# A change to a kernel

A Trainium2 kernel in Tile for eight cores. Each change is traced through the code before it is run; then its result is given, and at the end why.

## The kernel

This version passes the check below. Lines that stand in the diff are not repeated here, as marked.

~~~python
# ... lines 1 to 12 stand in the diff
    return {"x": (("core_a", "core_b", "hbm"), None, None, None)}
# ... lines 14 to 20 stand in the diff
            c[32 * j + r, 128 + 64 + r] = 1
            c[32 * j + r, 384:420] = mask[r]
        for r in range(4):
            c[32 * j + r, 256 + 32 + r] = 1
            c[32 * j + r, 256 + 96 + r] = 1
            c[32 * j + r, 420:456] = mask[32 + r]
    return c.astype(ml_dtypes.bfloat16)
def kernel(tc, ins, outs):
    nc = tc.nc
    V, S, G, T, Y = nc.vector, nc.scalar, nc.gpsimd, nc.tensor, nc.sync
    x, Wt = ins["x"], ins["L0_tok_W"]
    Wa, ba, Wo, bo = ins["L0_attn_W_attn"], ins["L0_attn_b_attn"], ins["L0_attn_W_o"], ins["L0_attn_b_o"]
    rw, w1, b1, w2, b2 = (ins["L0_ffn_" + k] for k in ("router_w", "w1", "b1", "w2", "b2"))
    out = outs[0]
# ... lines 35 to 315 stand in the diff
~~~

## The check

Each version is built for the chip and then run in the instruction-level simulator with its race detector on. The run must end, and the outputs must be finite and agree with the reference within bounds. A version can fail by a data race, a semaphore race, a deadlock, NaN or inf, wrong values, a read of memory that it has not written, or a refusal by the build. The simulator fills memory that was never written with NaN and refuses most reads of bytes that still belong to an earlier tile. Tile gives a tile its slot at its first write; tiles of one tag take their slots in the order in which the code first writes them, while other ready work may be reordered; a deadlock over slots is found when the kernel is built.

## Change 1, to the kernel above

~~~diff
--- before.py
+++ after.py
@@ -1,12 +1,13 @@
 import numpy as np
 import ml_dtypes
 from concourse import mybir, bass
+from concourse.replica_groups import get_cc_xor_peer_info
 BF = mybir.dt.bfloat16
 F32 = mybir.dt.float32
 AF = mybir.ActivationFunctionType
 ALU = mybir.AluOpType
 AX = mybir.AxisListType
-NT = 288
+NH = 144
 NEG = -30000.0
 EPS = 1e-5
 def input_shard_spec():
@@ -14,7 +15,8 @@
 def _consts():
     c = np.zeros((128, 456), np.float32)
     c[:, 0:128] = np.eye(128)
-    mask = np.triu(np.full((36, 36), NEG, np.float32), 1)
+    pos = np.arange(36)
+    mask = np.where(pos[None, :] > pos[:, None], NEG, 0.0)
     for j in range(4):
         for r in range(32):
             c[32 * j + r, 128 + r] = 1
@@ -35,281 +37,354 @@
     cdram = nc.inline_tensor(_consts())
     with (
         tc.sbuf_pool(name="sb", bufs=1) as sb,
-        tc.sbuf_pool(name="hp", bufs=2) as hp,
-        tc.psum_pool(name="ps", bufs=6) as ps,
+        tc.sbuf_pool(name="hp", bufs=3) as hp,
+        tc.psum_pool(name="ps", bufs=2) as ps,
+        tc.psum_pool(name="pd", bufs=2) as pd,
         tc.psum_pool(name="pacc", bufs=1) as pacc,
     ):
         def bank(name, dt=F32):
             return ps.tile([128, 512 if dt == F32 else 1024], dt, name=name, tag="bank")
-        xs = sb.tile([128, 4, 6, 96], BF, name="xs")
-        wt = sb.tile([128, 16, 192], BF, name="wt")
+        def dbank(name, dt=F32):
+            return pd.tile([128, 2, 512 if dt == F32 else 1024], dt, name=name, tag="dbank")
+        xs = sb.tile([72, 2, 16, 6, 16], BF, name="xs")
+        xg = sb.tile([72, 2, 2, 6, 8, 16], BF, name="xg")
+        wt = sb.tile([128, 2, 3, 192], BF, name="wt")
         cst = sb.tile([128, 456], BF, name="cst")
         wa = sb.tile([96, 6, 192], BF, name="wa")
         wo = sb.tile([96, 2, 192], BF, name="wo")
         rwt = sb.tile([8, 192], BF, name="rwt")
-        V.memset(xs[:], 0.0)
-        V.memset(wt[:], 0.0)
+        xd = x.rearrange("(hf b) c (gy py) w -> hf (b c gy) (py w)", hf=2, py=16)
         for hf in range(2):
-            for c in range(3):
-                eng = (Y, S)[hf]
-                for b in range(4):
-                    eng.dma_start(
-                        out=xs[64 * hf + 16 * c:64 * hf + 16 * c + 16, b],
-                        in_=x[4 * hf + b, c].rearrange("(gy py) w -> py gy w", py=16))
-        for hf in range(2):
-            for c in range(3):
-                Y.dma_start(
-                    out=wt[64 * hf + 16 * c:64 * hf + 16 * c + 16],
-                    in_=Wt.rearrange("(py px c) e -> c py px e", py=16, px=16)[c])
+            Y.dma_start(out=xs[:, hf].rearrange("p a b c -> p (a b c)"), in_=xd[hf])
         S.dma_start(out=cst[:], in_=cdram[:, :])
-        S.dma_start(out=wa[:], in_=Wa.rearrange("(k p) i -> p k i", p=96))
-        S.dma_start(out=wo[:], in_=Wo.rearrange("(k p) i -> p k i", p=96))
-        S.dma_start(out=rwt[:], in_=rw[:, :])
-        ident = cst[:, 0:128]
-        WAT = sb.tile([97, 2, 3, 12, 32], BF, name="WAT")
+        S.dma_start(out=wt[:].rearrange("p h c e -> p h (c e)"),
+                    in_=Wt.rearrange("(h p c) e -> p h (c e)", h=2, c=3))
+        G.dma_start(out=wa[:], in_=Wa.rearrange("(k p) i -> p k i", p=96))
+        WAT = sb.tile([97, 2, 2, 12, 32], BF, name="WAT")
         WVT = sb.tile([97, 2, 192], BF, name="WVT")
         WOT = sb.tile([97, 2, 192], BF, name="WOT")
         RT = sb.tile([96, 2, 8], BF, name="RT")
         V.memset(WAT[:], 0.0)
-        Y.dma_start(out=WAT[96:97, 1, 0:2, :, 0:16],
+        G.dma_start(out=WAT[96:97, 1, :, :, 0:16],
                     in_=ba[0:384].rearrange("(o t h d) -> o t h d", o=1, t=2, h=12))
-        Y.dma_start(out=WVT[96:97, 1, :], in_=ba[384:576].rearrange("(o d) -> o d", o=1))
-        Y.dma_start(out=WOT[96:97, 1, :], in_=bo.rearrange("(o d) -> o d", o=1))
-        w1s = sb.tile([97, 2, 8, 768], BF, name="w1s")
+        G.dma_start(out=WVT[96:97, 1, :], in_=ba[384:576].rearrange("(o d) -> o d", o=1))
+        G.dma_start(out=wo[:], in_=Wo.rearrange("(k p) i -> p k i", p=96))
+        G.dma_start(out=WOT[96:97, 1, :], in_=bo.rearrange("(o d) -> o d", o=1))
+        G.dma_start(out=rwt[:], in_=rw[:, :])
+        w1s = sb.tile([97, 2, 8, 128, 6], BF, name="w1s")
         w2s = sb.tile([128, 8, 6, 192], BF, name="w2s")
         b2s = sb.tile([8, 192], BF, name="b2s")
-        G.dma_start(out=w1s[96:97, 1], in_=b1.rearrange("(o e) f -> o e f", o=1))
         G.dma_start(out=b2s[:], in_=b2[:, :])
+        G.dma_start(out=w1s[96:97, 1].rearrange("o e p k -> o e (p k)"), in_=b1.rearrange("(o e) f -> o e f", o=1))
         for e in range(8):
-            G.dma_start(out=w1s[0:96, :, e, :], in_=w1[e].rearrange("(k p) f -> p k f", p=96))
-            G.dma_start(out=w2s[:, e], in_=w2[e].rearrange("(k p) c -> p k c", p=128))
-        for k in range(2):
-            pt = bank("pwa", BF)
-            for r in range(6):
-                T.transpose(pt[0:96, r * 96:(r + 1) * 96], wa[:, r, k * 96:(k + 1) * 96], ident[0:96, 0:96])
-            S.copy(WAT[0:96, k, 0:2, :, 0:16], pt[0:96, 0:384].rearrange("p (t h d) -> p t h d", t=2, h=12))
-            S.copy(WVT[0:96, k, :], pt[0:96, 384:576])
-            pt = bank("pwo", BF)
-            for r in range(2):
-                T.transpose(pt[0:96, r * 96:(r + 1) * 96], wo[:, r, k * 96:(k + 1) * 96], ident[0:96, 0:96])
-            T.transpose(pt[0:96, 192:200], rwt[:, k * 96:(k + 1) * 96], ident[0:8, 0:8])
-            S.copy(WOT[0:96, k, :], pt[0:96, 0:192])
-            S.copy(RT[:, k, :], pt[0:96, 192:200])
-        h = sb.tile([72, 4, 192], F32, name="h")
-        hn = sb.tile([72, 4, 192], BF, name="hn")
-        hnT = sb.tile([97, 2, 288], BF, name="hnT")
-        V.memset(hnT[96:97, :, :], 1.0)
-        epsT = sb.tile([128, 1], F32, name="epsT")
-        V.memset(epsT[:], EPS)
-        def layernorm(src, dst, stats, mv, rstd):
-            for g in range(4):
-                V.bn_stats(out=stats[:, g, :], in_=src(g))
-                V.bn_aggr(out=mv[:, g, :], in_=stats[:, g, :])
-            S.activation(rstd[:], mv[:, :, 1], AF.Ln, bias=epsT[0:72, :])
-            S.activation(rstd[:], rstd[:], AF.Exp, scale=-0.5)
-            for g in range(4):
-                V.tensor_scalar(dst[:, g, :], src(g), mv[:, g, 0:1], rstd[:, g:g + 1], ALU.subtract, ALU.mult)
-        def to_T(src, dst):
-            for g in range(4):
-                pt = bank("ptr", BF)
+            Y.dma_start(out=w1s[0:96, :, e].rearrange("p k a b -> p k (a b)"),
+                        in_=w1[e].rearrange("(k p) f -> p k f", p=96))
+            Y.dma_start(out=w2s[:, e], in_=w2[e].rearrange("(p k) c -> p k c", k=6))
+        ident = cst[:, 0:128]
+        nhalf = sb.tile([128, 8], F32, name="nhalf")
+        G.memset(nhalf[:], -0.5)
+        P = sb.tile([128, 4, 12, 64], BF, name="P")
+        G.memset(P[:].bitcast(F32), 0.0)
+        S.preload_act_table(AF.Exp)
+        def weights_T():
+            for k in range(2):
+                pt = bank("pwa", BF)
+                for r in range(6):
+                    T.transpose(pt[0:96, r * 96:(r + 1) * 96], wa[:, r, k * 96:(k + 1) * 96], ident[0:96, 0:96])
+                S.copy(WAT[0:96, k, :, :, 0:16], pt[0:96, 0:384].rearrange("p (t h d) -> p t h d", t=2, h=12))
+                V.tensor_copy(WVT[0:96, k, :], pt[0:96, 384:576])
+        def weights_T2():
+            for k in range(2):
+                pt = bank("pwo", BF)
+                for r in range(2):
+                    T.transpose(pt[0:96, r * 96:(r + 1) * 96], wo[:, r, k * 96:(k + 1) * 96], ident[0:96, 0:96])
+                T.transpose(pt[0:96, 192:200], rwt[:, k * 96:(k + 1) * 96], ident[0:8, 0:8])
+                S.copy(WOT[0:96, k, :], pt[0:96, 0:192])
+                S.copy(RT[:, k, :], pt[0:96, 192:200])
+        H = [dict() for _ in range(2)]
+        for hf in range(2):
+            d = H[hf]
+            d["h"] = sb.tile([72, 2, 192], F32, name=f"h{hf}")
+            d["hnT"] = sb.tile([97, 2, NH + 32], BF, name=f"hnT{hf}")
+            d["yT"] = sb.tile([97, 2, NH], BF, name=f"yT{hf}")
+            d["hn2T"] = sb.tile([97, 2, NH], BF, name=f"hn2T{hf}")
+            d["Vs"] = sb.tile([128, 2, 12, 17], BF, name=f"Vs{hf}")
+            d["QT"] = sb.tile([128, 3 * NH + 32], BF, name=f"QT{hf}")
+            d["KT"] = sb.tile([128, 3 * NH], BF, name=f"KT{hf}")
+            d["h2"] = sb.tile([72, 2, 192], F32, name=f"h2{hf}")
+            d["h2T"] = sb.tile([96, 2, NH], BF, name=f"h2T{hf}")
+            d["xT"] = sb.tile([128, 2, 3, 4, 6, 6], BF, name=f"xT{hf}")
+            G.memset(d["hnT"][:], 0.0)
+            G.memset(d["hnT"][96:97], 1.0)
+            G.memset(d["yT"][96:97], 1.0)
+            G.memset(d["hn2T"][96:97], 1.0)
+            G.memset(d["Vs"][:], 1.0)
+            G.memset(d["QT"][:, 3 * NH:], 0.0)
+        def rstd_of(mv, name):
+            r = sb.tile([72, 2], F32, name=name)
+            G.tensor_scalar(r[:], mv[:, :, 1], EPS, None, ALU.add)
+            G.tensor_tensor(r[:], r[:], nhalf[0:72, 0:2], ALU.pow)
+            return r
+        def to_T(src, dst, name):
+            pt = bank(name, BF)
+            for k in range(2):
+                for g in range(2):
+                    T.transpose(pt[0:96, (2 * k + g) * 72:(2 * k + g + 1) * 72],
+                                src[:, g, k * 96:(k + 1) * 96], ident[0:72, 0:72])
+            S.copy(dst[0:96, :, 0:NH], pt[0:96, 0:2 * NH].rearrange("p (k t) -> p k t", k=2))
+        def embed_T(hf):
+            d = H[hf]
+            for ph in range(2):
+                (V.tensor_copy if ph == 0 else S.copy)(
+                    xg[:, hf, ph], xs[:, hf, 8 * ph:8 * ph + 8].rearrange("p a g b -> p g a b"))
+                pt = bank("pxt", BF)
+                for gx in range(6):
+                    T.transpose(pt[:, gx * 72:(gx + 1) * 72], xg[:, hf, ph, gx].rearrange("p a b -> p (a b)"), ident[0:72, 0:72])
+                for c in range(3):
+                    src = pt[:, 0:432].rearrange("p (gx b c gy) -> p c b gy gx", gx=6, b=4, c=3)[:, c]
+                    (V.tensor_copy if c != 1 else S.copy)(d["xT"][:, ph, c], src)
+        def embed(hf):
+            d = H[hf]
+            hn = sb.tile([72, 2, 192], BF, name=f"hn{hf}")
+            st = sb.tile([72, 2, 6], F32, name=f"st{hf}")
+            mv = sb.tile([72, 2, 2], F32, name=f"mv{hf}")
+            pe = bank("pe")
+            for g in range(2):
+                n = 0
+                for ph in range(2):
+                    for c in range(3):
+                        T.matmul(pe[0:72, g * 192:(g + 1) * 192],
+                                 lhsT=d["xT"][:, ph, c, 2 * g:2 * g + 2].rearrange("p b x y -> p (b x y)"),
+                                 rhs=wt[:, ph, c, :], start=(n == 0), stop=(n == 5))
+                        n += 1
+                S.copy(d["h"][:, g, :], pe[0:72, g * 192:(g + 1) * 192])
+                V.bn_stats(out=st[:, g, :], in_=pe[0:72, g * 192:(g + 1) * 192])
+                V.bn_aggr(out=mv[:, g, :], in_=st[:, g, :])
+            rs = rstd_of(mv, f"rs{hf}")
+            for g in range(2):
+                V.tensor_scalar(hn[:, g, :], d["h"][:, g, :], mv[:, g, 0:1], rs[:, g:g + 1], ALU.subtract, ALU.mult)
+            to_T(hn, d["hnT"], "phn")
+        def qkv(hf):
+            d = H[hf]
+            hnT = d["hnT"]
+            for t in range(2):
+                pq = bank("pq")
+                for c in range(3):
+                    for k in range(2):
+                        kk = 96 + k
+                        T.matmul(pq[:, c * NH:(c + 1) * NH],
+                                 lhsT=WAT[0:kk, k, t, 4 * c:4 * c + 4, :].rearrange("p h d -> p (h d)"),
+                                 rhs=hnT[0:kk, k, 0:NH], start=(k == 0), stop=(k == 1))
+                if t == 0:
+                    S.mul(d["QT"][:, 0:3 * NH], pq[:, 0:3 * NH], 0.25)
+                else:
+                    V.tensor_copy(d["KT"][:], pq[:, 0:3 * NH])
+            pv = bank("pv")
+            for p in range(2):
+                for i in range(2):
+                    img = 2 * p + i
+                    for k in range(2):
+                        kk = 96 + k
+                        T.matmul(pv[64 * p:64 * p + 64, i * 192:(i + 1) * 192],
+                                 lhsT=hnT[0:kk, k, img * 36:img * 36 + 64], rhs=WVT[0:kk, k, :],
+                                 start=(k == 0), stop=(k == 1))
+            V.tensor_copy(d["Vs"][:, :, :, 0:16], pv[:, 0:384].rearrange("p (i h d) -> p i h d", i=2, h=12))
+        def attn(hf):
+            d = H[hf]
+            QT, KT = d["QT"], d["KT"]
+            PT = sb.tile([128, 4, 3, 128], BF, name=f"PT{hf}")
+            Pv = P[:, :, 6 * hf:6 * hf + 6, :]
+            sbk = [dbank("psS"), dbank("psS")]
+            for m in range(2):
+                for j in range(4):
+                    r0 = 32 * j
+                    T.matmul(sbk[j // 2][:, j % 2, 0:216].rearrange("p (n k) -> p n k", k=36),
+                             lhsT=cst[r0:r0 + 32, 128 + 128 * m:256 + 128 * m],
+                             rhs=cst[r0:r0 + 32, 384 + 36 * m:420 + 36 * m].unsqueeze(1).to_broadcast([32, 6, 36]),
+                             start=(m == 0), stop=False, tile_position=(r0, 0), skip_group_check=True)
+            for jp in range(2):
+                for hh in range(3):
+                    for p in range(2):
+                        n = 2 * hh + p
+                        for i in range(2):
+                            img = 2 * p + i
+                            o = hh * NH + img * 36
+                            for jj in range(2):
+                                r0 = 32 * (2 * jp + jj)
+                                T.matmul(sbk[jp][64 * i:64 * i + 64, jj, n * 36:(n + 1) * 36],
+                                         lhsT=QT[r0:r0 + 32, o:o + 64], rhs=KT[r0:r0 + 32, o:o + 36],
+                                         start=False, stop=True, tile_position=(r0, 64 * i), skip_group_check=True)
+            for jp in range(2):
+                mx = sb.tile([128, 2, 6], F32, name=f"mx{hf}{jp}")
+                Dd = sb.tile([128, 2, 6, 36], F32, name=f"Dd{hf}{jp}")
+                sv = sbk[jp][:, :, 0:216].rearrange("p j (n k) -> p j n k", k=36)
+                V.tensor_reduce(mx[:], sv, AX.X, ALU.max)
+                V.tensor_tensor(Dd[:], sv, mx[:].unsqueeze(3).to_broadcast([128, 2, 6, 36]), ALU.subtract)
+                S.activation(Pv[:, 2 * jp:2 * jp + 2, :, 0:36], Dd[:], AF.Exp)
+                pt = bank("ppt", BF)
+                for jj in range(2):
+                    j = 2 * jp + jj
+                    for hh in range(3):
+                        T.transpose(pt[:, (3 * jj + hh) * 128:(3 * jj + hh + 1) * 128],
+                                    Pv[:, j, 2 * hh:2 * hh + 2, :].rearrange("p n k -> p (n k)"), ident[:])
+                S.copy(PT[:, 2 * jp:2 * jp + 2].rearrange("p j h q -> p (j h q)"), pt[:, 0:768])
+            y = sb.tile([128, 2, 192], BF, name=f"y{hf}")
+            pys = dbank("py")
+            for hd in range(12):
+                hh, j = hd // 4, hd % 4
+                for i in range(2):
+                    for p in range(2):
+                        T.matmul(pys[64 * i:64 * i + 64, p, hd * 17:(hd + 1) * 17],
+                                 lhsT=PT[64 * p:64 * p + 36, j, hh, 64 * i:64 * i + 64],
+                                 rhs=d["Vs"][64 * p:64 * p + 36, i, hd, :], start=True, stop=True)
+            rc = sb.tile([128, 2, 12], F32, name=f"rc{hf}")
+            yv = pys[:, :, 0:204].rearrange("p a (h d) -> p a h d", h=12)
+            V.reciprocal(rc[:], yv[:, :, :, 16])
+            V.tensor_tensor(y[:].rearrange("p a (h d) -> p a h d", h=12), yv[:, :, :, 0:16],
+                            rc[:].unsqueeze(3).to_broadcast([128, 2, 12, 16]), ALU.mult)
+            pt = bank("pyt", BF)
+            for p in range(2):
                 for k in range(2):
-                    T.transpose(pt[0:96, k * 72:(k + 1) * 72], src[:, g, k * 96:(k + 1) * 96], ident[0:72, 0:72])
-                S.copy(dst[0:96, :, g * 72:(g + 1) * 72], pt[0:96, 0:144].rearrange("p (k t) -> p k t", k=2))
-        for g in range(4):
-            p0 = 64 * (g // 2)
-            pe = bank("pe")
-            for px in range(16):
-                xv = xs[p0:p0 + 48, 2 * (g % 2):2 * (g % 2) + 2].rearrange(
-                    "p b gy (gx px) -> p (b gy gx) px", px=16)
-                T.matmul(pe[0:72, 0:192], lhsT=xv[:, :, px], rhs=wt[p0:p0 + 48, px, :],
-                         start=(px == 0), stop=(px == 15))
-            S.copy(h[:, g, :], pe[0:72, 0:192])
-        st1 = sb.tile([72, 4, 6], F32, name="st1")
-        mv1 = sb.tile([72, 4, 2], F32, name="mv1")
-        rs1 = sb.tile([72, 4], F32, name="rs1")
-        layernorm(lambda g: h[:, g, :], hn, st1, mv1, rs1)
-        to_T(hn, hnT)
-        QT = sb.tile([128, 3, 288], BF, name="QT")
-        KT = sb.tile([128, 3, 288], BF, name="KT")
-        for t, dst in ((0, QT), (1, KT)):
-            for c in range(3):
-                pq = bank("pq")
+                    T.transpose(pt[0:96, (2 * p + k) * 128:(2 * p + k + 1) * 128],
+                                y[:, p, k * 96:(k + 1) * 96], ident[:])
+            for p in range(2):
+                S.copy(d["yT"][0:96, :, p * 72:(p + 1) * 72].rearrange("p k (i q) -> p k i q", i=2),
+                       pt[0:96, p * 256:(p + 1) * 256].rearrange("p (k i q) -> p k i q", k=2, i=2)[:, :, :, 0:36])
+        def post(hf):
+            d = H[hf]
+            hn2 = sb.tile([72, 2, 192], BF, name=f"hn2{hf}")
+            h2b = sb.tile([72, 2, 192], BF, name=f"h2b{hf}")
+            st = sb.tile([72, 2, 6], F32, name=f"st2{hf}")
+            mv = sb.tile([72, 2, 2], F32, name=f"mv2{hf}")
+            h2 = d["h2"]
+            for p in range(2):
+                po = bank("po")
                 for k in range(2):
                     kk = 96 + k
-                    T.matmul(pq[:, 0:288], lhsT=WAT[0:kk, k, t, 4 * c:4 * c + 4, :].rearrange("p h d -> p (h d)"),
-                             rhs=hnT[0:kk, k, :], start=(k == 0), stop=(k == 1))
-                if t == 0:
-                    S.mul(dst[:, c, :], pq[:, 0:288], 0.25)
-                else:
-                    V.tensor_copy(dst[:, c, :], pq[:, 0:288])
-        Vs = sb.tile([100, 4, 12, 17], BF, name="Vs")
-        V.memset(Vs[:], 1.0)
-        for hb in range(2):
-            pv = bank("pv")
-            for b in range(2):
-                for i in range(2):
-                    img = 2 * (2 * hb + b) + i
+                    T.matmul(po[0:72, 0:192], lhsT=d["yT"][0:kk, k, p * 72:(p + 1) * 72], rhs=WOT[0:kk, k, :],
+                             start=(k == 0), stop=(k == 1))
+                V.tensor_tensor(h2[:, p, :], po[0:72, 0:192], d["h"][:, p, :], ALU.add)
+                V.bn_stats(out=st[:, p, :], in_=h2[:, p, :])
+                V.bn_aggr(out=mv[:, p, :], in_=st[:, p, :])
+            rs = rstd_of(mv, f"rs2{hf}")
+            for p in range(2):
+                V.tensor_scalar(hn2[:, p, :], h2[:, p, :], mv[:, p, 0:1], rs[:, p:p + 1], ALU.subtract, ALU.mult)
+            to_T(hn2, d["hn2T"], "phn2")
+            G.tensor_copy(h2b[:], h2[:])
+            to_T(h2b, d["h2T"], "ph2")
+        io = sb.tile([72, 8], F32, name="io")
+        G.iota(io[:], pattern=[[1, 8]], base=0, channel_multiplier=0, allow_small_or_imprecise_dtypes=True)
+        def router(hf):
+            d = H[hf]
+            n = lambda s: f"{s}{hf}"
+            lg = sb.tile([72, 2, 8], F32, name=n("lg"))
+            pl = bank("pl")
+            for g in range(2):
+                for k in range(2):
+                    T.matmul(pl[0:72, g * 8:(g + 1) * 8], lhsT=d["hn2T"][0:96, k, g * 72:(g + 1) * 72],
+                             rhs=RT[:, k, :], start=(k == 0), stop=(k == 1))
+            V.tensor_copy(lg[:], pl[0:72, 0:16].rearrange("p (g e) -> p g e", g=2))
+            m8 = sb.tile([72, 2, 8], F32, name=n("m8"))
+            i8 = sb.tile([72, 2, 8], mybir.dt.uint32, name=n("i8"))
+            i8f = sb.tile([72, 2, 8], F32, name=n("i8f"))
+            for g in range(2):
+                V.max(out=m8[:, g, :], in_=lg[:, g, :])
+                V.max_index(out=i8[:, g, :], in_max=m8[:, g, :], in_values=lg[:, g, :])
+            V.tensor_copy(i8f[:], i8[:])
+            th = sb.tile([72, 2], F32, name=n("th"))
+            g1 = sb.tile([72, 2, 2], F32, name=n("g1"))
+            V.tensor_tensor(th[:], m8[:, :, 0], m8[:, :, 1], ALU.subtract)
+            S.activation(th[:], th[:], AF.Tanh, scale=0.5)
+            V.tensor_scalar(g1[:, 0, :], th[:], 0.5, 0.5, ALU.mult, ALU.add)
+            V.tensor_scalar(g1[:, 1, :], th[:], -0.5, 0.5, ALU.mult, ALU.add)
+            gates = sb.tile([72, 2, 2, 8], F32, name=n("gates"))
+            gb = sb.tile([72, 2, 8], BF, name=n("gb"))
+            for r in range(2):
+                V.tensor_tensor(gates[:, r], i8f[:, :, r:r + 1].to_broadcast([72, 2, 8]),
+                                io[:].unsqueeze(1).to_broadcast([72, 2, 8]), ALU.is_equal)
+                V.tensor_tensor(gates[:, r], gates[:, r], g1[:, r, :].unsqueeze(2).to_broadcast([72, 2, 8]), ALU.mult)
+            V.tensor_tensor(gb[:], gates[:, 0], gates[:, 1], ALU.add)
+            gT = sb.tile([8, NH], BF, name=n("gT"))
+            pt = bank("pgt", BF)
+            for g in range(2):
+                T.transpose(pt[0:8, g * 72:(g + 1) * 72], gb[:, g, :], ident[0:72, 0:72])
+            V.tensor_copy(gT[:], pt[0:8, 0:NH])
+            gB = sb.tile([128, 8, NH], BF, name=n("gB"))
+            for e0 in range(0, 8, 3):
+                ne = min(3, 8 - e0)
+                pg = bank("pg")
+                for e in range(ne):
+                    T.matmul(pg[:, e * NH:(e + 1) * NH], lhsT=ident[0:8, e0 + e:e0 + e + 1].to_broadcast([8, 128]),
+                             rhs=gT[:], start=True, stop=True)
+                V.tensor_copy(gB[:, e0:e0 + ne, :], pg[:, 0:ne * NH].rearrange("p (e t) -> p e t", e=ne))
+            d["gT"], d["gB"] = gT, gB
+        def moe(hf):
+            d = H[hf]
+            hn2T, gT, gB = d["hn2T"], d["gT"], d["gB"]
+            acc = pacc.tile([128, 512], F32, name=f"acc{hf}")
+            for k in range(2):
+                T.matmul(acc[0:96, k * NH:(k + 1) * NH], lhsT=b2s[:, k * 96:(k + 1) * 96], rhs=gT[:],
+                         start=(k == 0), stop=False, skip_group_check=True)
+            for e in range(8):
+                hT = hp.tile([128, 2, 3, NH], BF, name="hT")
+                hG = hp.tile([128, 2, 3, NH], BF, name="hG")
+                p1 = dbank("p1")
+                for f in range(6):
                     for k in range(2):
                         kk = 96 + k
-                        T.matmul(pv[64 * b:64 * b + 36, i * 192:(i + 1) * 192],
-                                 lhsT=hnT[0:kk, k, img * 36:(img + 1) * 36], rhs=WVT[0:kk, k, :],
-                                 start=(k == 0), stop=(k == 1))
-            for b in range(2):
-                V.tensor_copy(Vs[64 * b:64 * b + 36, 2 * hb:2 * hb + 2, :, 0:16],
-                              pv[64 * b:64 * b + 36, 0:384].rearrange("p (i h d) -> p i h d", i=2, h=12))
-        P = sb.tile([100, 4, 12, 64], BF, name="P")
-        G.memset(P[:], 0.0)
-        Dd = sb.tile([100, 4, 12, 36], F32, name="Dd")
-        mx = sb.tile([100, 4, 12], F32, name="mx")
-        PT = sb.tile([128, 24, 100], BF, name="PT")
-        for j in range(4):
-            r0 = 32 * j
-            psj = bank("psS")
-            for m in range(2):
-                T.matmul(psj[0:100, 0:432].rearrange("p (n k) -> p n k", k=36),
-                         lhsT=cst[r0:r0 + 32, 128 + 128 * m:228 + 128 * m],
-                         rhs=cst[r0:r0 + 32, 384 + 36 * m:420 + 36 * m].unsqueeze(1).to_broadcast([32, 12, 36]),
-                         start=(m == 0), stop=False, tile_position=(r0, 0), skip_group_check=True)
-            for hh in range(3):
-                for p in range(4):
-                    n = 4 * hh + p
-                    for i in range(2):
-                        img = 2 * p + i
-                        T.matmul(psj[64 * i:64 * i + 36, n * 36:(n + 1) * 36],
-                                 lhsT=QT[r0:r0 + 32, hh, img * 36:(img + 1) * 36],
-                                 rhs=KT[r0:r0 + 32, hh, img * 36:(img + 1) * 36],
-                                 start=False, stop=True, tile_position=(r0, 64 * i), skip_group_check=True)
-            sv = psj[0:100, 0:432].rearrange("p (n k) -> p n k", k=36)
-            V.tensor_reduce(mx[:, j, :], sv, AX.X, ALU.max)
-            V.tensor_tensor(Dd[:, j], sv, mx[:, j, :].unsqueeze(2).to_broadcast([100, 12, 36]), ALU.subtract)
-            S.activation(P[:, j, :, 0:36], Dd[:, j], AF.Exp)
-            pt = bank("ppt", BF)
-            for m in range(6):
-                T.transpose(pt[:, m * 100:(m + 1) * 100],
-                            P[:, j, 2 * m:2 * m + 2, :].rearrange("p n k -> p (n k)"), ident[0:100, 0:100])
-            V.tensor_copy(PT[:, 6 * j:6 * j + 6, :], pt[:, 0:600].rearrange("p (m q) -> p m q", m=6))
-        y = sb.tile([100, 4, 192], BF, name="y")
-        rc = sb.tile([100, 4, 12], F32, name="rc")
-        G.memset(y[:], 0.0)
-        for b in range(2):
-            py = bank("py")
-            for pp in range(2):
-                p = 2 * pp + b
-                for hd in range(12):
-                    hh, j = hd // 4, hd % 4
-                    blk = 6 * j + (4 * hh + p) // 2
-                    for i in range(2):
-                        T.matmul(py[64 * i:64 * i + 36, (pp * 12 + hd) * 17:(pp * 12 + hd + 1) * 17],
-                                 lhsT=PT[64 * b:64 * b + 36, blk, 64 * i:64 * i + 36],
-                                 rhs=Vs[64 * b:64 * b + 36, 2 * pp + i, hd, :],
-                                 start=True, stop=True)
-            for i in range(2):
-                r = slice(64 * i, 64 * i + 36)
-                yv = py[r, 0:408].rearrange("p (a h d) -> p a h d", a=2, h=12)
-                rcv = rc[r].rearrange("p (a b) h -> p a b h", b=2)[:, :, b, :]
-                V.reciprocal(rcv, yv[:, :, :, 16])
-                V.tensor_tensor(
-                    y[r].rearrange("p (a b) (h d) -> p a b h d", b=2, h=12)[:, :, b],
-                    yv[:, :, :, 0:16], rcv.unsqueeze(3).to_broadcast([36, 2, 12, 16]), ALU.mult)
-        yT = sb.tile([97, 2, 288], BF, name="yT")
-        V.memset(yT[96:97, :, :], 1.0)
-        h2 = sb.tile([72, 4, 192], F32, name="h2")
-        for p in range(4):
-            pt = bank("pyt", BF)
-            for k in range(2):
-                T.transpose(pt[0:96, k * 100:(k + 1) * 100], y[:, p, k * 96:(k + 1) * 96], ident[0:100, 0:100])
-            for i in range(2):
-                S.copy(yT[0:96, :, p * 72 + 36 * i:p * 72 + 36 * i + 36],
-                       pt[0:96, 0:200].rearrange("p (k q) -> p k q", k=2)[:, :, 64 * i:64 * i + 36])
-            po = bank("po")
-            for k in range(2):
-                kk = 96 + k
-                T.matmul(po[0:72, 0:192], lhsT=yT[0:kk, k, p * 72:(p + 1) * 72], rhs=WOT[0:kk, k, :],
-                         start=(k == 0), stop=(k == 1))
-            V.tensor_tensor(h2[:, p, :], po[0:72, 0:192], h[:, p, :], ALU.add)
-        hn2 = sb.tile([72, 4, 192], BF, name="hn2")
-        h2b = sb.tile([72, 4, 192], BF, name="h2b")
-        hn2T = sb.tile([97, 2, 288], BF, name="hn2T")
-        h2T = sb.tile([96, 2, 288], BF, name="h2T")
-        V.memset(hn2T[96:97, :, :], 1.0)
-        st2 = sb.tile([72, 4, 6], F32, name="st2")
-        mv2 = sb.tile([72, 4, 2], F32, name="mv2")
-        rs2 = sb.tile([72, 4], F32, name="rs2")
-        layernorm(lambda g: h2[:, g, :], hn2, st2, mv2, rs2)
-        to_T(hn2, hn2T)
-        V.tensor_copy(h2b[:], h2[:])
-        to_T(h2b, h2T)
-        lg = sb.tile([72, 4, 8], F32, name="lg")
-        pl = bank("pl")
-        for g in range(4):
-            for k in range(2):
-                T.matmul(pl[0:72, g * 8:(g + 1) * 8], lhsT=hn2T[0:96, k, g * 72:(g + 1) * 72], rhs=RT[:, k, :],
-                         start=(k == 0), stop=(k == 1))
-        V.tensor_copy(lg[:], pl[0:72, 0:32].rearrange("p (g e) -> p g e", g=4))
-        m8 = sb.tile([72, 4, 8], F32, name="m8")
-        i8 = sb.tile([72, 4, 8], mybir.dt.uint32, name="i8")
-        i8f = sb.tile([72, 4, 8], F32, name="i8f")
-        io = sb.tile([72, 8], F32, name="io")
-        G.iota(io[:], pattern=[[1, 8]], base=0, channel_multiplier=0, allow_small_or_imprecise_dtypes=True)
-        for g in range(4):
-            V.max(out=m8[:, g, :], in_=lg[:, g, :])
-            V.max_index(out=i8[:, g, :], in_max=m8[:, g, :], in_values=lg[:, g, :])
-        V.tensor_copy(i8f[:], i8[:])
-        th = sb.tile([72, 4], F32, name="th")
-        g1 = sb.tile([72, 2, 4], F32, name="g1")
-        V.tensor_tensor(th[:], m8[:, :, 0], m8[:, :, 1], ALU.subtract)
-        S.activation(th[:], th[:], AF.Tanh, scale=0.5)
-        V.tensor_scalar(g1[:, 0, :], th[:], 0.5, 0.5, ALU.mult, ALU.add)
-        V.tensor_scalar(g1[:, 1, :], th[:], -0.5, 0.5, ALU.mult, ALU.add)
-        gates = sb.tile([72, 2, 4, 8], F32, name="gates")
-        gb = sb.tile([72, 4, 8], BF, name="gb")
-        for r in range(2):
-            V.tensor_tensor(gates[:, r], i8f[:, :, r:r + 1].to_broadcast([72, 4, 8]),
-                            io[:].unsqueeze(1).to_broadcast([72, 4, 8]), ALU.is_equal)
-            V.tensor_tensor(gates[:, r], gates[:, r], g1[:, r, :].unsqueeze(2).to_broadcast([72, 4, 8]), ALU.mult)
-        V.tensor_tensor(gb[:], gates[:, 0], gates[:, 1], ALU.add)
-        gT = sb.tile([8, 288], BF, name="gT")
-        pt = bank("pgt", BF)
-        for g in range(4):
-            T.transpose(pt[0:8, g * 72:(g + 1) * 72], gb[:, g, :], ident[0:72, 0:72])
-        V.tensor_copy(gT[:], pt[0:8, 0:288])
-        gB = sb.tile([128, 8, 288], BF, name="gB")
-        for e in range(8):
-            pg = bank("pg")
-            T.matmul(pg[:, 0:288], lhsT=ident[0:8, e:e + 1].to_broadcast([8, 128]), rhs=gT[:], start=True, stop=True)
-            V.tensor_copy(gB[:, e, :], pg[:, 0:288])
-        acc = [pacc.tile([128, 512], F32, name=f"acc{k}") for k in range(2)]
-        for k in range(2):
-            T.matmul(acc[k][0:96, 0:288], lhsT=b2s[:, k * 96:(k + 1) * 96], rhs=gT[:], start=True, stop=False)
-        for e in range(8):
-            hT = hp.tile([128, 6, 288], BF, name="hT")
-            hG = hp.tile([128, 6, 288], BF, name="hG")
-            for f in range(6):
-                p1 = bank("p1")
+                        T.matmul(p1[:, f // 3, (f % 3) * NH:(f % 3 + 1) * NH], lhsT=w1s[0:kk, k, e, :, f],
+                                 rhs=hn2T[0:kk, k, :], start=(k == 0), stop=(k == 1))
+                S.activation(hT[:].rearrange("p a b t -> p a (b t)"), p1[:, :, 0:3 * NH], AF.Gelu)
+                for a in range(2):
+                    V.tensor_tensor(hG[:, a], hT[:, a], gB[:, e:e + 1, :].to_broadcast([128, 3, NH]), ALU.mult)
+                for f in range(6):
+                    for k in range(2):
+                        T.matmul(acc[0:96, k * NH:(k + 1) * NH], lhsT=w2s[:, e, f, k * 96:(k + 1) * 96],
+                                 rhs=hG[:, f // 3, f % 3], start=False, stop=(e == 7 and f == 5),
+                                 skip_group_check=True)
+            oT = sb.tile([96, 2, NH], BF, name=f"oT{hf}")
+            V.tensor_tensor(oT[:], acc[0:96, 0:2 * NH].rearrange("p (k t) -> p k t", k=2), d["h2T"][:], ALU.add)
+            mine = sb.tile([72, 2, 192], BF, name=f"mine{hf}")
+            pt = bank("pot", BF)
+            for j in range(2):
                 for k in range(2):
-                    kk = 96 + k
-                    T.matmul(p1[:, 0:288], lhsT=w1s[0:kk, k, e, f * 128:(f + 1) * 128], rhs=hn2T[0:kk, k, :],
-                             start=(k == 0), stop=(k == 1))
-                S.activation(hT[:, f, :], p1[:, 0:288], AF.Gelu)
-                V.tensor_tensor(hG[:, f, :], hT[:, f, :], gB[:, e, :], ALU.mult)
-            for f in range(6):
-                for k in range(2):
-                    T.matmul(acc[k][0:96, 0:288], lhsT=w2s[:, e, f, k * 96:(k + 1) * 96], rhs=hG[:, f, :],
-                             start=False, stop=(e == 7 and f == 5))
-        oT = sb.tile([96, 2, 288], BF, name="oT")
-        for k in range(2):
-            V.tensor_tensor(oT[:, k, :], acc[k][0:96, 0:288], h2T[:, k, :], ALU.add)
-        mine = sb.tile([96, 576], BF, name="mine")
-        pt = bank("pot", BF)
-        for j in range(3):
-            for k in range(2):
-                T.transpose(pt[0:96, j * 192 + k * 96:j * 192 + (k + 1) * 96],
-                            oT[:, k, :].rearrange("p (t j) -> p t j", j=3)[:, :, j], ident[0:96, 0:96])
-        V.tensor_copy(mine[:], pt[0:96, 0:576])
-        every = sb.tile([96, 8, 576], BF, name="every")
-        with tc.collective(replica_groups=[list(range(8))], shared_outs=[every[:]], sems=1) as cc:
-            (recv,) = cc.sems
-            inc = cc.remote_dma_broadcast_einops(every[:], mine[:], remote_sem=recv, repeat="R p f -> S p R f")
-            cc.wait_inc(recv, inc, acquire=[every[:]])
-        ov = out.rearrange("(r b) n c -> r (b n c)", r=8).rearrange("r (p f) -> p r f", p=96)
-        Y.dma_start(out=ov, in_=every[:])
+                    T.transpose(pt[0:72, j * 192 + k * 96:j * 192 + (k + 1) * 96],
+                                oT[:, k, :].rearrange("p (q j) -> p j q", j=2)[:, j],
+                                ident[0:96, 0:96])
+            V.tensor_copy(mine[:].rearrange("p j c -> p (j c)"), pt[0:72, 0:384])
+            d["mine"] = mine
+        every = [sb.tile([72, 7, 384], BF, name=f"every{hf}") for hf in range(2)]
+        ov = out.rearrange("(r hf b) n c -> hf r (b n c)", r=8, hf=2).rearrange("hf r (p f) -> hf p r f", p=72)
+        embed_T(0)
+        weights_T()
+        embed(0)
+        embed_T(1)
+        embed(1)
+        qkv(0)
+        weights_T2()
+        attn(0)
+        qkv(1)
+        post(0)
+        attn(1)
+        post(1)
+        router(0)
+        router(1)
+        with tc.collective(replica_groups=[list(range(8))], shared_outs=[e[:] for e in every], sems=2) as cc:
+            for hf in range(2):
+                moe(hf)
+                mine = H[hf]["mine"][:].rearrange("p j c -> p (j c)")
+                Y.dma_start(out=ov[hf][:, 0, :], in_=mine)
+                for arm in tc.SwitchCoreId([mybir.EngineType.Pool], n=128):
+                    base, rank = arm.logical - arm.logical % 8, arm.logical % 8
+                    if rank:
+                        peer = get_cc_xor_peer_info(arm.logical % 128, rank, node_id_4=arm.node_id_4)
+                        cc.remote_dma(every[hf][:, rank - 1, :], mine, remote_sem=cc.sems[hf],
+                                      pid=peer.peer_pid, routing_id=peer.peer_routing_id,
+                                      dma_engine_mask=peer.peer_dma_mask)
+                    else:
+                        inc = sum(bin(get_cc_xor_peer_info((base + r) % 128, r, node_id_4=arm.node_id_4).peer_dma_mask).count("1")
+                                  for r in range(1, 8))
+                        if hf == 0:
+                            cc.wait_entry_barrier(synchronizes=[e[:] for e in every])
+                        cc.wait_inc(cc.sems[hf], inc, acquire=[every[hf][:]])
+                Y.dma_start(out=ov[hf][:, 1:8, :], in_=every[hf][:])
~~~

### Trace

1. Hunks in order.
   - Import of `get_cc_xor_peer_info`; `NT` becomes `NH = 144`; the mask is written with `np.where`.
   - Pools: `hp` 3, `ps` 2, new `pd` 2 (two-bank tiles), `pacc` 1.
   - Loads: `xs` is [72,2,16,6,16], new `xg`, `wt` is [128,2,3,192]; weights move between the Y, S and G queues; `w1s` and `w2s` get a new hidden-unit order.
   - Setup: `nhalf`, `P`, `preload_act_table`; per-half tiles in `H`.
   - Functions: `embed_T`, `embed`, `qkv`, `attn`, `post`, `router`, `moe`, once per half.
   - Collective: `remote_dma` inside `SwitchCoreId`, two semaphores, `every` [72,7,384] per half.

2. Mask. `np.triu(full, 1)` puts NEG where column exceeds row; `pos[None,:] > pos[:,None]` is the same condition. Equal.

3. PSUM space. `ps` takes 2 banks. A `pd` tile is 2x512 fp32 = 4 KiB = 2 banks, twice = 4. `acc0` and `acc1` take 2. The total is 8 of 8. SBUF shrinks in `xs` and `wt`; the largest tiles are `w1s` at 24576 B and `w2s` at 18432 B per partition, far from the limit.

4. Image load. `xd` makes rows (b c gy) = 4*3*6 = 72 of (py w) = 1536 contiguous elements; strides 27648, 9216, 1536 merge. All 72 partitions of `xs` are written, so the removed memset of `xs` has no reader left. The queues now carrying `w1`/`w2` are HWDGE, which by the Trainium skill's DMA page cannot cast. Are these inputs bf16? `x`, `Wt` and `Wa` already went over Y or S into BF tiles in the passing code, so inputs arrive as bf16; the dtype declaration of `w1` itself is not printed.

5. Patch layout. For `ph`, `xg[:, hf, ph, gx]` holds (py%8, px) = 128 columns; its transpose lands on partition (py%8)*16+px, columns gx*72+(b c gy). `Wt` as `(h p c)` with h=2, c=3 gives p=128, the same index. The view `p c b gy gx` turns columns into token order b*36+gy*6+gx. First trip: ph=0, gx=0, columns 0..71; last: gx=5, 360..431, inside the 1024-element bank. The transposes have even width and aligned starts.

6. `embed`: six matmuls per g into `pe[0:72, g*192:...]`. The start for g=1 clears written-bits of the bank, not data, and g=0 is already closed. Reads by S and V of the same bank are serialized by Tile.
   The norm's `rstd_of` moves to G: `mv` and `nhalf` are SBUF, so Pool is allowed. The Trainium skill does not say whether `pow` is accepted there; no printed line contradicts it. `nhalf` is memset first.

7. `qkv`. Three groups of 144 columns fill 432 of 512, each closed before the next opens. `hnT` is 176 wide: img=3 reads 108..171, and columns 144..175 were memset to 0, with row 96 set to 1. `QT` is 464 wide; hh=2, img=3 reads 396..459, and the tail 432..463 was zeroed. `Vs` is set to 1, then columns 0..15 overwritten on all 128 rows.

8. `attn` scores. Bank j is `sbk[j//2][:, j%2]`. Mask matmul m=0 starts over all four quadrants, m=1 adds, then QK adds with `start=False`. Could two row tiles meet in one bank, which the Trainium skill's PSUM page warns about? r0 = 32*(2*jp+jj) pairs with bank (jp,jj), and the mask uses r0 = 32*j with bank j: one row tile per bank. Closed.
   Rows 36..63 of each half hold other tokens' scores without mask, finite, and are dropped later. The mask matmul with M=128 writes all rows of 216 columns, so no unwritten word is read.

9. `attn` output. `P` is zeroed by G through an fp32 view; exp writes keys 0..35. Six transposes fill 768 of 1024 columns. `pys[64*i.., p]` uses row tile 64*p and bank p, so again one row tile per bank. Slot question: `py` is the third `dbank`, needing the slot of `sbk[0]`; its last reader is the subtract at jp=0, which does not wait on `py`. No cycle. The denominators in column 16 are at least about 1 on every row. The `yT` copy takes q 0..35 of each 64 block to token img*36+q.

10. `router`. Three gate broadcasts per bank use 432 columns, the last trip 288. `gB` is written for e = 0..7.

11. `moe` accumulation. Both k groups share the `acc` bank. Does k=1 lose its start? k=0 starts and clears the whole bank in quadrants 0..2; k=1 with `start=False` finds clear bits in columns 144..287 and overwrites, the idiom the PSUM page gives. No later start touches that bank. Closed.
    Hidden order: `w1s[..., :, f]` is unit 6*a+f on partition a; `w2` as `(p k)` with k=6 is row 6*p+k. They match, and `b1` is laid out by (p k) too. `p1` uses two banks, 432 columns each.

12. Output rows. `mine[q, j*192+...]` is token 2q+j, matching (b n c) = 72*384. `out` as (r hf b) is 8*2*4 = 64 images.

13. Collective traffic. A core of rank r sends to core xor r, which is rank 0: r=1 goes to slot 0, r=7 to slot 6. Rank 0 waits `inc`, the sum over r = 1..7 of the mask bits of the same call each sender makes, on `cc.sems[hf]`, one semaphore per half. Two halves cannot fill each other's count. Slots are disjoint. Rank 0 writes `mine` at r=0 and slots 0..6 at r=1..7: correct.
    Entry order: rank 0 sends nothing and so calls `wait_entry_barrier` itself at hf=0; the sender-side wait is inside `remote_dma` and not printed. While Pool waits at hf=0, `moe(1)` uses no Pool instruction, so it does not stall.

14. Other cores. On ranks 1..7 nothing writes `every`, yet `Y.dma_start(out=ov[hf][:, 1:8, :], in_=every[hf][:])` runs there and moves NaN to their copy of `out`, with their own `mine` at r=0. This is an intended gather to rank 0: every sender targets it, and only it waits. Whether the check reads copies on ranks 1..7 is not in the printed lines. If it does, the NaN is certain; if it takes the output from rank 0, the result is complete and correct.

15. Weighing. Embedding, attention, accumulation, slots and semaphore counts close. The riskiest access is the read of `every`: on rank 0 it is closed by `cc.wait_inc(cc.sems[hf], inc, acquire=[every[hf][:]])`; on the others it stays open. With `out` a full tensor that a single core holds complete, the forecast is a pass, with NaN on the other ranks as the main risk.

Verdict before the run: it passes the check (chance of passing: 66 in 100).

### Result

The version read memory that it had not written, or went out of bounds.

~~~text
concourse.bass_interp.WorkerFailure: Worker process crashed during simulation: 6 (exit code 1)
Worker 6 raised RuntimeError: Attempt to read data for sbuf tensor every0_192 (id: 43) accessed memory that's uninitialized
~~~

## Trying a fix

Step 14 found it: worker 6 has rank 5 and never receives, so `every0` (`every[0]`; `_192` and `id: 43` are likely tool suffixes) is uninitialized when `ov[hf][:, 1:8, :]` reads it. Every core needs all seven peers' blocks, as before the change, if the check compares each core's `out`; zeros would then leave wrong outputs.

~~~diff
--- before.py
+++ after.py
@@ -354,5 +354,5 @@
             V.tensor_copy(mine[:].rearrange("p j c -> p (j c)"), pt[0:72, 0:384])
             d["mine"] = mine
-        every = [sb.tile([72, 7, 384], BF, name=f"every{hf}") for hf in range(2)]
+        every = [sb.tile([72, 8, 384], BF, name=f"every{hf}") for hf in range(2)]
         ov = out.rearrange("(r hf b) n c -> hf r (b n c)", r=8, hf=2).rearrange("hf r (p f) -> hf p r f", p=72)
         embed_T(0)
@@ -374,17 +374,17 @@
                 moe(hf)
                 mine = H[hf]["mine"][:].rearrange("p j c -> p (j c)")
-                Y.dma_start(out=ov[hf][:, 0, :], in_=mine)
                 for arm in tc.SwitchCoreId([mybir.EngineType.Pool], n=128):
                     base, rank = arm.logical - arm.logical % 8, arm.logical % 8
-                    if rank:
-                        peer = get_cc_xor_peer_info(arm.logical % 128, rank, node_id_4=arm.node_id_4)
-                        cc.remote_dma(every[hf][:, rank - 1, :], mine, remote_sem=cc.sems[hf],
+                    for r in range(1, 8):
+                        peer = get_cc_xor_peer_info(arm.logical % 128, r, node_id_4=arm.node_id_4)
+                        cc.remote_dma(every[hf][:, rank, :], mine, remote_sem=cc.sems[hf],
                                       pid=peer.peer_pid, routing_id=peer.peer_routing_id,
                                       dma_engine_mask=peer.peer_dma_mask)
-                    else:
-                        inc = sum(bin(get_cc_xor_peer_info((base + r) % 128, r, node_id_4=arm.node_id_4).peer_dma_mask).count("1")
-                                  for r in range(1, 8))
-                        if hf == 0:
-                            cc.wait_entry_barrier(synchronizes=[e[:] for e in every])
-                        cc.wait_inc(cc.sems[hf], inc, acquire=[every[hf][:]])
-                Y.dma_start(out=ov[hf][:, 1:8, :], in_=every[hf][:])
+                    inc = sum(bin(get_cc_xor_peer_info((base + (rank ^ r)) % 128, r, node_id_4=arm.node_id_4).peer_dma_mask).count("1")
+                              for r in range(1, 8))
+                    cc.wait_inc(cc.sems[hf], inc, acquire=[every[hf][:]])
+                    G.dma_start(out=ov[hf][:, rank, :], in_=mine)
+                    if rank > 0:
+                        G.dma_start(out=ov[hf][:, 0:rank, :], in_=every[hf][:, 0:rank, :])
+                    if rank < 7:
+                        G.dma_start(out=ov[hf][:, rank + 1:8, :], in_=every[hf][:, rank + 1:8, :])
~~~

Each core sends its block to all seven xor peers at slot `rank`, waits for its seven senders' mask bits, and reads only the received slots; its own row comes from `mine`. The eighth slot adds 768 bytes per partition per half. Unprinted parts remain a risk: the entry wait likely inside `remote_dma`, seven sends per arm, and DMAs inside arms. Numerical faults or detector reports from the rewritten halves may also have been hidden. Chance of passing: 58 in 100.

The patched version passed the check.

The run confirms that sending to all seven peers removes the unwritten read; the patched version was not run on a chip. It cures the fault but gives up the gather to rank 0 and output on the Y queue: Pool now holds the hf=1 sends behind hf=0's arrivals. "Every core needs all seven peers' blocks" is not proven: the printed check does not say whose `out` it compares. The entry wait inside `remote_dma` remains a guess.

## Why change 1 failed

The deciding rule comes from the stated check: a DMA's read of an SBUF tile that the version has not written fails in itself. Before the change, `remote_dma_broadcast_einops` with `repeat=` filled the receive buffer on all cores, and `wait_inc` acquired it before the output DMA. By the code, rank 0's result does not depend on the other ranks' reads; a chip would likely store stale bytes in their `out` (not run on a chip).

The trace in hindsight. Step 14 judged the read only by whether "the check reads copies on ranks 1..7". That assumed that NaN would travel silently to the output. The stated check lists a read of unwritten memory as a failure, so where the bytes go is irrelevant. Step 15 called the read "open" yet forecast a pass.

Step 13's "While Pool waits at hf=0" does not hold for `cc.wait_inc`, which as written executes nothing and holds no engine; whether the entry barrier holds Pool is not printed. The DMA after the switch waits for the largest count of any arm, and the join pads the sending ranks up to it, so nothing there holds their read back for data. The slot mapping and the separate semaphores in that step stand. In the patched version the output DMAs in the arm are Pool's own, and those that read `every[hf]` do wait for the count.

Step 3 is wrong that `xs` shrinks: per partition it grows from 4*6*96 to 2*16*6*16 bf16 elements, 4608 to 6144 bytes, and only `wt` shrinks; the space still suffices.

To carry over. When an all-core broadcast becomes a gather to one rank, check every read of the receive buffer that still runs on the sending ranks: under this check a DMA's read of an unwritten SBUF tile fails at once, whoever uses the result.
